# A change to a kernel

A Trainium2 kernel in raw Bass. Each change is traced through the code before it is run; then its result is given, and at the end why.

## The inputs

From the reference program:

~~~python
kernel_name = 'mk_conv_attn_hybrid_d2_conv_nchw128_1d9f73'
~~~

The reference program's inputs, by name, type and shape:

~~~text
x: float32 [4, 128, 64, 64]
L0_conv_pe: float32 [4096, 128]
L0_conv_norm_g: float32 [128]
L0_conv_norm_b: float32 [128]
L0_conv_conv1_w: float32 [128, 1, 3, 3]
L0_conv_conv1_b: float32 [128]
L0_conv_ca1_w: float32 [32, 128]
L0_conv_ca2_w: float32 [128, 32]
L0_conv_conv2_w: float32 [128, 1, 3, 3]
L0_conv_conv2_b: float32 [128]
L0_conv_head_w: float32 [1, 128]
L0_conv_head_b: float32 [1]
L0_conv_in_proj_w: float32 [512, 128]
L0_conv_conv1d_w: float32 [256, 4]
L0_conv_conv1d_b: float32 [256]
L0_conv_x_proj_w: float32 [40, 256]
L0_conv_dt_proj_w: float32 [256, 8]
L0_conv_dt_proj_b: float32 [256]
L0_conv_A_log: float32 [256, 16]
L0_conv_D: float32 [256]
L0_conv_out_proj_w: float32 [128, 256]
L1_attn_W_qkv: float32 [128, 384]
L1_attn_W_out: float32 [128, 128]
L1_attn_b_out: float32 [128]
L1_ffn_router_w: float32 [128, 8]
L1_ffn_router_b: float32 [8]
L1_ffn_expert_w: float32 [8, 128, 128]
L1_ffn_expert_b: float32 [8, 128]
~~~

## The kernel

This version passes the check below. Parts that the changes do not touch are left out, as marked.

~~~python
import numpy as np
import concourse.bass as bass
from concourse import mybir
from contextlib import ExitStack
F32, BF16, F16, I32 = mybir.dt.float32, mybir.dt.bfloat16, mybir.dt.float16, mybir.dt.int32
ALU, ACT, AX = mybir.AluOpType, mybir.ActivationFunctionType, mybir.AxisListType
B, C, H, W = 4, 128, 64, 64
L = H * W
PS = 4
NP_ = (H // PS) * (W // PS)
TT = NP_ // 128
OFF = PS * PS
NT = TT * OFF
DI, DS, DR, DC = 2 * C, 16, C // 16, 4
HD = DI // 128
CH = 512
NCH = L // CH
PW = W + 2
HEADS, DH = 4, 32
# ... lines 20 to 24 left out
class Chain:
    def __init__(self, eng, sem):
        self.eng, self.sem, self.n = eng, sem, 0
    def __call__(self, ins):
        self.n += 1
        ins.then_inc(self.sem, 1)
        self.eng.wait_ge(self.sem, self.n)
class Kernel:
# ... lines 33 to 40 left out
        self.wz = sb("wz", [128, DI])
        self.wx = sb("wx", [128, DI])
        self.taps = sb("taps", [128, HD, DC])
        self.xpw = sb("xpw", [128, HD, 128])
        self.dtw = sb("dtw", [128, DI])
        self.sel = sb("sel", [128, 32, 128], BF16)
# ... lines 47 to 72 left out
        self.R = sb("arena", [128, ARENA])
        self.ps = ctx.enter_context(nc.psum_tensor("ps", [128, 8 * CH], F32))
    def sem(self, name):
        if name not in self.sems:
            self.sems[name] = self.ctx.enter_context(self.nc.semaphore(name))
        return self.sems[name]
    def clear(self, but=0):
        nums = sorted(s.num for s in self.sems.values())
        self.nc.all_engine_barrier(sems_to_clear=range(nums[but], nums[-1] + 1))
    def ready_table(self, act, func, n):
        if n > 1:
            act.wait_ge(self.sem("table_ready"), n - 1)
        act.activation(self.small[:, S_WARM:S_WARM + 1], self.ones[:, 0:1], func).then_inc(self.sem("table_ready"), 1)
# ... lines 86 to 89 left out
    def bank(self, n, cols=CH, at=0):
        return self.ps[:, n * CH + at:n * CH + at + cols]
    def at(self, off, n):
        return self.R[:, off:off + n]
# ... lines 94 to 100 left out
    at = (t * PS + y) * n
    return tiles[:, at:at + n].rearrange("p (x h w) -> p x h w", x=PS, w=W // PS)
def setup(k):
    nc, w = k.nc, k.ins
    loaded, zeroed, built = k.sem("weights_loaded"), k.sem("zeroed"), k.sem("masks_built")
    pieces = []
# ... lines 107 to 109 left out
    for n, at in (("L0_conv_conv1d_b", C_CB), ("L0_conv_dt_proj_b", C_DTB), ("L0_conv_D", C_D)):
# ... lines 111 to 194 left out
    k.clear(but=1)
X_AT, PAD1_AT, PAD2_AT, FEAT_AT, SQ_AT, XT_AT, PE_AT, X1_AT, XP_AT, DIAG_AT = 39936, 4096, 8704, 13312, 17408, 21504, 25600, 29696, 33800, 37896
def score_and_sort(k, b):
# ... lines 198 to 203 left out
    S = k.small
# ... lines 205 to 217 left out
    csm, hmm, hre, amm, ca_s, sums, sq_s = (k.sem(n) for n in ("csum_ready", "hid_mm", "hid_relu", "att_mm", "att_ready", "channel_sums", "squares"))
# ... lines 219 to 458 left out
XC_AT, SZ_AT, DBC_AT, XI_AT = 0, 8192, 16384, 20480
STEPS_AT = 33792
def halves(t):
    return t.rearrange("p (h n) -> p h n", h=HD)
class Steps:
    def __init__(self, k, dt_banks):
        self.k, self.dt_banks = k, dt_banks
        at = [STEPS_AT]
# ... lines 467 to 470 left out
        self.ab, self.onep, self.rx = take(HD * CH), take(HD * CH), take(HD * CH)
        self.rest = take(CH)
        self.pieces = [take(CH // 2).bitcast(BF16) for _ in range(2)]
        self.end = at[0]
        self.dbc = k.at(DBC_AT, L)
        self.xc = k.at(XC_AT, HD * L).rearrange("p (h n) -> p h n", h=HD)
        (self.dt_mm, self.ab_s, self.e_s, self.w_s, self.m_s, self.ln_s, self.rx_s, self.sum_mm, self.dt_s, self.u_s, self.hi_s, self.mid_s,
         self.r_s, self.pc_s) = (k.sem(n) for n in (
             "dt_mm", "dt_abs", "dt_exp", "dt_onep", "dt_one_minus", "dt_ln", "dt_relu", "dt_sum_mm", "dt_ready", "u_ready", "high_ready",
             "middle_ready", "remainder", "pieces_ready"))
    def credit_first(self, eng):
        for s, n in ((self.dt_mm, HD), (self.ab_s, 2), (self.e_s, 1), (self.w_s, 1), (self.m_s, 1), (self.ln_s, 1), (self.rx_s, 2),
                     (self.sum_mm, HD), (self.dt_s, HD), (self.u_s, 1), (self.hi_s, 1), (self.mid_s, 1), (self.r_s, 1), (self.pc_s, 1)):
            eng.sem_inc(s, n)
    def tensor_dt(self, pe, c, h):
        k = self.k
        pe.matmul(k.bank(self.dt_banks[h]), k.dtw[:, h * 128:(h + 1) * 128], self.dbc[:, cols_of(c)], start=True, stop=True)\
            .then_inc(self.dt_mm, 1)
    def tensor_sum(self, pe, c, q, h, parts):
        k = self.k
        bank = k.bank(self.dt_banks[h])
        def add(t, n):
            return pe.matmul(bank, k.ident[:, :], halves(t)[:, h, :], start=n == 0, stop=n == 3)
        if 0 in parts:
            pe.wait_ge(self.rx_s, c * HD + HD)
            add(self.rx, 0)
        if 1 in parts:
            pe.wait_ge(self.e_s, c + 1)
            add(self.ab, 1)
        if 2 in parts:
            pe.wait_ge(self.m_s, c + 1)
            add(self.dt[q], 2)
        if 3 in parts:
            pe.wait_ge(self.ln_s, c + 1)
            add(self.onep, 3).then_inc(self.sum_mm, 1)
    def scalar_abs(self, act, c, h):
        k = self.k
        act.wait_ge(self.dt_mm, c * HD + (h + 1))
        bank, bias = k.bank(self.dt_banks[h]), k.cols[:, C_DTB + h:C_DTB + h + 1]
        act.activation(halves(self.ab)[:, h, :], bank, ACT.Abs, bias=bias).then_inc(self.ab_s, 1)
        act.activation(halves(self.rx)[:, h, :], bank, ACT.Relu, bias=bias).then_inc(self.rx_s, 1)
    def scalar_exp(self, act, c):
        act.wait_ge(self.ab_s, c * 2 + 2)
        act.activation(self.ab, self.ab, ACT.Exp, scale=-1.0).then_inc(self.e_s, 1)
    def scalar_one_plus(self, act, c):
        act.wait_ge(self.e_s, c + 1)
        act.activation(self.onep, self.ab, ACT.Identity, bias=self.k.cols[:, C_ONE:C_ONE + 1]).then_inc(self.w_s, 1)
    def scalar_one_minus(self, act, c, q):
        act.wait_ge(self.w_s, c + 1)
        act.activation(self.dt[q], self.onep, ACT.Identity, scale=-1.0, bias=self.k.cols[:, C_ONE:C_ONE + 1]).then_inc(self.m_s, 1)
    def scalar_log(self, act, c):
        act.wait_ge(self.w_s, c + 1)
        act.activation(self.onep, self.onep, ACT.Ln).then_inc(self.ln_s, 1)
    def scalar_dt(self, act, c, q, h):
        act.wait_ge(self.sum_mm, c * HD + (h + 1))
        act.activation(halves(self.dt[q])[:, h, :], self.k.bank(self.dt_banks[h]), ACT.Copy).then_inc(self.dt_s, 1)
    def scalar_high(self, act, c, q):
        act.activation(self.pieces[q][0:96, :], self.dbc[0:96, cols_of(c)], ACT.Copy).then_inc(self.hi_s, 1)
    def scalar_middle(self, act, c, q):
        act.wait_ge(self.r_s, c + 1)
        act.activation(self.pieces[q][0:64, :], self.rest[0:64, :], ACT.Copy).then_inc(self.mid_s, 1)
    def pool_wait(self, pool, sem, value):
        pool.wait_ge(sem, value)
        pool.sem_inc(self.k.sem("pool_waits_met"), 1)
    def pool_remainder(self, pool, c, q):
        self.pool_wait(pool, self.hi_s, c + 1)
        pool.tensor_tensor(self.rest[0:64, :], self.dbc[0:64, cols_of(c)], self.pieces[q][0:64, :], ALU.subtract).then_inc(self.r_s, 1)
    def pool_low(self, pool, c, q):
        self.pool_wait(pool, self.mid_s, c + 1)
        pool.tensor_tensor(self.pieces[q][0:32, :], self.rest[0:32, :], self.pieces[q][0:32, :], ALU.subtract).then_inc(self.pc_s, 1)
    def pool_u(self, pool, c, q):
# ... lines 542 to 548 stand in the diff
    sz = k.at(SZ_AT, HD * L).rearrange("p (h n) -> p h n", h=HD)
    dbc = k.at(DBC_AT, L)
# ... lines 551 to 590 stand in the diff
                    act.activation(xc[:, h, cols_of(c)], xc[:, h, cols_of(c)], ACT.Silu,
                                   bias=k.cols[:, C_CB + h:C_CB + h + 1]).then_inc(xc_s, 1)
# ... lines 593 to 636 stand in the diff
                        if t == 0:
                            dve.tensor_scalar(out, src, w, None, ALU.mult).then_inc(tap_s, 1)
# ... lines 639 to 656 stand in the diff
def scan(k):
    nc = k.nc
    B_BANK, C_BANK, X_BANK, DA_BANK, Y_BANK = 0, 1, 2, 3, 6
    steps = Steps(k, (X_BANK, X_BANK))
    xc = steps.xc
    sz = k.at(SZ_AT, HD * L).rearrange("p (h n) -> p h n", h=HD)
    low = [k.at(a, HD * CH) for a in range(DBC_AT + L, STEPS_AT, HD * CH)]
    dbx, hb = low[0:2], low[2:10]
    RING, LATE, CLATE = len(hb), 6, 2
    cs = [low[10 + i // 2][:, (i % 2) * CH:(i % 2 + 1) * CH] for i in range(4)]
# ... lines 667 to 681 stand in the diff
    lent_mm, lent_s, lent_dbx = (k.sem(n) for n in ("lent_b_mm", "lent_b_copied", "lent_dbx_ready"))
    da_ring = [p % 3 for p in range(HD * DS - 1)] + [1]
    def da(s, h):
        return k.bank(DA_BANK + da_ring[HD * s + h])
    def chunks(body, eng):
        for q in range(2):
            body(q, q, True)
        with eng.Fori(1, NCH // 2 - 1) as cc:
            for q in range(2):
                body(cc * 2 + q, q, True)
        body(NCH - 2, 0, True)
        body(NCH - 1, 1, False)
    def first(c):
        return isinstance(c, int) and c == 0
    with nc.Block() as block:
        @block.tensor
        def _(pe):
            def total(c, s):
                pe.wait_ge(hc_s, c * DS + (s + 1))
                if s == 0:
                    pe.wait_ge(fin_s, c + 1)
                    for h in range(HD):
                        pe.matmul(k.bank(Y_BANK + h), k.dmat[:, h, :], xc[:, h, cols_of(c)], start=True, stop=False)
                for h in range(HD):
                    last = pe.matmul(k.bank(Y_BANK + h), k.ident[:, :], halves(hb[s % RING])[:, h, :], start=False, stop=s == DS - 1)
                last.then_inc(y_mm, 1)
            def spread_c(c, s, q):
# ... lines 709 to 743 stand in the diff
                    if s >= CLATE:
                        spread_c(c, s - CLATE, q)
                    elif not first(c):
                        spread_c(c - 1, s - CLATE + DS, 1 - q)
                    if s >= LATE:
                        total(c, s - LATE)
                    elif not first(c):
                        total(c - 1, s - LATE + DS)
            chunks(body, pe)
            for s in range(DS - CLATE, DS):
                spread_c(NCH - 1, s, 1)
            for s in range(DS - LATE, DS):
                total(NCH - 1, s)
        @block.scalar
        def _(act):
            def copy_c(c, s):
                n = c * DS + s
                act.wait_ge(c_mm, n + 1)
# ... lines 762 to 773 stand in the diff
                    for h in range(HD):
                        back = 2 if s == 0 else 3
                        act.wait_ge(sc_s, c * (2 * DS) + (2 * s + h - back + 9))
                        act.activation(da(s, h), halves(dt[q])[:, h, :], ACT.Exp, scale=k.amat[:, h, s:s + 1]).then_inc(da_s, 1)
                        if h == 0:
                            act.wait_ge(sc_s, c * (2 * DS) + (2 * s + 6))
                            act.activation(k.hlast[:, (s - 2) % DS, :, :], halves(hb[(s - 2) % RING])[:, :, CH - 1:CH], ACT.Copy).then_inc(hl_s, 1)
                    if s >= CLATE:
# ... lines 782 to 809 stand in the diff
                copy_c(NCH - 1, s)
        @block.gpsimd
# ... lines 812 to 818 stand in the diff
                    if more or s < DS - 2:
# ... lines 820 to 836 stand in the diff
            pool.wait_ge(k.sem("h_zero"), 3)
            pool.sem_inc(hl_s, DS - 2)
            chunks(body, pool)
        @block.vector
        def _(dve):
            def inject(c, q, s):
                if s == 0:
# ... lines 844 to 850 stand in the diff
                dve.tensor_tensor(sz[:, :, cols_of(c)], k.bank(Y_BANK, 2 * CH).rearrange("p (h n) -> p h n", h=HD), sz[:, :, cols_of(c)],
                                  ALU.mult).then_inc(fin_s, 1)
            def body(c, q, more):
                inject(c, q, 0)
                for s in range(DS):
                    n = c * DS + s
# ... lines 857 to 873 stand in the diff
            dve.sem_inc(dbx_s, 1)
            dve.sem_inc(sc_s, 8)
            dve.sem_inc(fin_s, 1)
            steps.credit_first(dve)
            chunks(body, dve)
            finish(NCH - 1)
    k.clear()
T_AT = 20480
def unsort(k, b):
    nc = k.nc
# ... lines 884 to 887 left out
    with nc.Block() as block:
# ... lines 889 to 899 left out
        def _(pe):
            for i in range(NT):
                u, o = i // OFF, i % OFF
                for h in range(HD):
                    first = u * 128 * OFF + o
                    last = pe.matmul(k.ps[:, i * 128:(i + 1) * 128], y[:, h, first:first + 127 * OFF + 1:OFF], k.outw[:, h, :],
# ... lines 906 to 920 left out
        def _(act):
            for g in range(0, NT // 4):
                act.wait_ge(o_mm, g + 1)
                act.activation(om[:, g * CH:(g + 1) * CH], k.bank(g), ACT.Copy).then_inc(o_ev, 1)
# ... lines 925 to 937 left out
def normalize(k, dve, act, tn_at, x_at, eps):
    x, tn = k.at(x_at, L), k.at(tn_at, L)
    S = k.small
# ... lines 941 to 951 left out
    dve.tensor_scalar(rs, mv[:, :, 1], eps, None, ALU.add).then_inc(var_s, 1)
    dve.wait_ge(std_s, 1)
    dve.reciprocal(rs, rs).then_inc(st_s, 1)
    dve.wait_ge(st_s, NT + 1)
    for i in range(NT):
        dve.tensor_scalar(tn[:, i * 128:(i + 1) * 128], x[:, i * 128:(i + 1) * 128], mv[:, i, 0:1], rs[:, i:i + 1],
                          ALU.subtract, ALU.mult).then_inc(tn_s, 1)
TN_AT, TNT_AT = 24576, 28672
QF_AT, KF_AT, KH_AT, KL_AT, QH_AT, QL_AT = 0, 4096, 8192, 10240, 40960, 24576
QS_AT, KS_AT, V_AT, SUM_AT, RL_AT = 0, 32768, 16384, 26624, 43008
# ... lines 962 to 969 left out
def qkv(k):
# ... lines 971 to 980 left out
    S = k.small
# ... lines 982 to 987 left out
    with nc.Block() as block:
# ... lines 989 to 1018 left out
        def _(act):
# ... lines 1020 to 1023 left out
            for g in range(NG):
                act.wait_ge(tr, g + 1)
                act.activation(tnt[:, g * CH:(g + 1) * CH], k.bank(g), ACT.Copy).then_inc(tr_ev, 1)
            for m in (K_, Q_):
                for c in range(NCH):
                    act.wait_ge(mm, m * NCH + c + 1)
                    act.activation(full[m][:, c * CH:(c + 1) * CH], k.bank(c), ACT.Copy).then_inc(kept, 1)
# ... lines 1031 to 1035 left out
            for g in range(NG):
                act.wait_ge(vmm, g + 1)
                act.activation(v[:, g * CH:(g + 1) * CH], k.bank(g), ACT.Copy).then_inc(vev, 1)
            act.wait_ge(split_s, 3)
            for h in range(HEADS):
                act.wait_ge(q0_mm, h + 1)
                act.activation(qstack[:, h, 0:CH], k.bank(h), ACT.Copy).then_inc(k.sem("q0_stacked"), 1)
        @block.vector
        def _(dve):
            normalize(k, dve, None, TN_AT, T_AT, 1e-5)
            step = Chain(dve, k.sem("v_chain"))
            def split(m, a, b):
                step(dve.tensor_scalar(hi[m][:, a:b], full[m][:, a:b], sc[:, m:m + 1], None, ALU.mult))
                dve.scalar_tensor_tensor(lo[m][:, a:b], full[m][:, a:b], sc[:, m:m + 1], hi[m][:, a:b], ALU.mult, ALU.subtract)\
                    .then_inc(split_s, 1)
            for m in (K_, Q_):
# ... lines 1052 to 1060 left out
                step(dve.reciprocal(s, s))
                step(dve.scalar_tensor_tensor(x, x, s, s, ALU.mult, ALU.mult))
                step(dve.tensor_scalar(s, s, SPLIT, None, ALU.mult))
# ... lines 1064 to 1069 left out
            dve.tensor_tensor(u, mx[:, 0:1], mx[:, 1:2], ALU.mult).then_inc(root_s, 1)
            dve.wait_ge(umm, 1)
            dve.tensor_scalar(k.flag[0:1, 0:1], k.bank(4, 1)[0:1, :], (SAFE / SCALE) ** 2 / C, None, ALU.is_gt).then_inc(k.sem("flag"), 1)
        @block.sync
        def _(sp):
            sp.wait_ge(split_s, 1)
            stack_heads(k, sp, KS_AT, KH_AT, KL_AT, (0, 2), 0, L, stacked)
            sp.wait_ge(stacked, 4 * HEADS * 16)
    k.clear()
def staged_queries(k):
    return [k.at(QL_AT + i * 2 * CH, 2 * CH).bitcast(F16).rearrange("p (h n) -> p h n", h=HEADS) for i in range(2)]
def attend(k):
    qs, ks = (k.at(a, 2 * L).bitcast(F16).rearrange("p (h n) -> p h n", h=HEADS) for a in (QS_AT, KS_AT))
# ... lines 1083 to 1097 stand in the diff
    def tensor(pe):
        def ones_by(t, start, stop):
            for h in range(HEADS):
                last = pe.matmul(k.ps[32 * h:32 * h + 32, LS * CH:(LS + 1) * CH], k.ones[:, 0:32],
                                 t[h // 2][:, (h % 2) * CH:(h % 2 + 1) * CH], start=start, stop=stop, tile_position=(0, 32 * h))
# ... lines 1103 to 1110 stand in the diff
                last = pe.matmul(k.ps[32 * h:32 * h + 32, O * CH:(O + 1) * CH], v[:, j * 128 + 32 * h:j * 128 + 32 * h + 32],
# ... lines 1112 to 1121 stand in the diff
                    pe.wait_ge(exp_s, c * NPAIR + (p + (2 if p in (1, NPAIR - 1) else 1)))
                    for e in range(2):
                        h = 2 * a + e
                        for t in range(4):
                            last = pe.matmul(k.ps[32 * t:32 * t + 32, (2 * group[p] + e) * CH:(2 * group[p] + e + 1) * CH],
# ... lines 1127 to 1136 stand in the diff
                if j >= 5:
# ... lines 1138 to 1165 stand in the diff
                dve.wait_ge(exp_s, c * NPAIR + (p + 1 + 3))
                if p < 2:
                    dve.tensor_copy(acc[p % 2], probs[p % 8]).then_inc(acc_s, 1)
# ... lines 1169 to 1179 stand in the diff
    v, ao = k.at(V_AT, L), k.at(TNT_AT, L)
    probs = [k.at(8192 + i * 2 * CH, 2 * CH) for i in range(4)]
    mb = k.at(12288, HEADS * CH).rearrange("p (h n) -> p h n", h=HEADS)
    diag, mcol = k.at(14336, 128), k.small[:, 150:151]
    acc = [k.at(SUM_AT + i * 2 * CH, 2 * CH) for i in range(2)]
    rl = k.at(RL_AT, CH)
    NJ, NPAIR, NR = L // 128, 2 * (L // 128), HEADS * CH // 128
    row_mm, max_s, diag_s, spread_mm, mb_s, s_mm, shift_s, exp_s, pv_s, acc_s, l_mm, l_s, norm_s = (k.sem(n) for n in (
        "rows_mm", "max_ready", "diag_ready", "max_spread", "max_saved", "scores_mm", "shifted", "probs_ready", "pv_mm",
        "probs_summed", "sums_mm", "sums_inverse", "chunk_normed"))
    O, LS = 6, 7
    def tensor(pe):
        def weigh(c, j):
            pe.wait_ge(exp_s, c * NPAIR + (2 * j + 2))
            for h in range(HEADS):
                last = pe.matmul(k.ps[32 * h:32 * h + 32, O * CH:(O + 1) * CH], v[:, j * 128 + 32 * h:j * 128 + 32 * h + 32],
                                 probs[(2 * j + h // 2) % 4][:, (h % 2) * CH:(h % 2 + 1) * CH],
                                 start=j == 0, stop=j == NJ - 1, tile_position=(0, 32 * h))
            last.then_inc(pv_s, 1)
        pe.wait_ge(k.sem("q_rest"), 4 * HEADS * 16)
        with pe.Fori(0, NCH) as c:
            pe.wait_ge(norm_s, c + 1)
            for r in range(NR):
                h, i = r // 4, r % 4
                pe.wait_ge(mb_s, c * NR + (r + 1))
                for g in range(NCH):
                    last = pe.matmul(k.bank(g), qs[:, h, bass.ds(c * CH + 128 * i, 128)], ks[:, h, g * CH:(g + 1) * CH],
# ... lines 1207 to 1211 left out
            for j in range(NJ):
                for a in range(2):
# ... lines 1214 to 1219 left out
                    last.then_inc(s_mm, 1)
# ... lines 1221 to 1223 left out
            pe.wait_ge(acc_s, c * NPAIR + NPAIR)
# ... lines 1225 to 1227 left out
            last.then_inc(l_mm, 1)
    def scalar(act):
        with act.Fori(0, NCH) as c:
            for p in range(NPAIR):
                act.wait_ge(shift_s, c * NPAIR + (p + 1 + 3))
                act.activation(probs[p % 4], probs[p % 4], ACT.Exp, scale=SCALE / SPLIT ** 2).then_inc(exp_s, 1)
    def vector(dve):
        dve.sem_inc(mb_s, 1)
        dve.sem_inc(shift_s, 3)
        dve.sem_inc(pv_s, 2)
        dve.sem_inc(norm_s, 1)
        with dve.Fori(0, NCH) as c:
            for r in range(NR):
# ... lines 1241 to 1244 left out
                dve.tensor_scalar(diag, k.ident[:, :], mcol, None, ALU.mult).then_inc(diag_s, 1)
# ... lines 1246 to 1248 left out
            def add(p):
                dve.wait_ge(exp_s, c * NPAIR + (p + 1))
                if p < 2:
                    dve.tensor_copy(acc[p], probs[p % 4]).then_inc(acc_s, 1)
                else:
                    dve.wait_ge(acc_s, c * NPAIR + (p - 1))
                    dve.tensor_tensor(acc[p % 2], acc[p % 2], probs[p % 4], ALU.add).then_inc(acc_s, 1)
            for p in range(NPAIR):
                a = p % 2
                dve.wait_ge(s_mm, c * NPAIR + (p + 1))
                dve.wait_ge(pv_s, c * NJ + (p // 2 + 1))
                if p >= 4:
                    dve.wait_ge(acc_s, c * NPAIR + (p - 3))
# ... lines 1262 to 1267 left out
            dve.wait_ge(l_mm, c + 1)
            dve.reciprocal(rl, k.bank(LS)).then_inc(l_s, 1)
            dve.wait_ge(l_s, c + 1)
            dve.wait_ge(pv_s, c * NJ + (NJ + 2))
# ... lines 1272 to 1274 left out
def attention_out(k):
    nc = k.nc
    t1, ao, ot = k.at(T_AT, L), k.at(TNT_AT, L), k.at(0, L)
# ... lines 1278 to 1302 left out
def attention(k):
    guarded, bounded = attend_guarded(k), attend(k)
    with k.nc.Block() as block:
        @block.sync
        def _(sp):
# ... lines 1308 to 1310 left out
            qs = k.at(QS_AT, 2 * L).bitcast(F16).rearrange("p (h n) -> p h n", h=HEADS)
            for c in range(1, NCH):
                if c >= 3:
                    sp.wait_ge(k.sem("scores_mm"), (c - 1) * 2 * (L // 128))
# ... lines 1315 to 1362 left out
        step = i + hb
        if step == 0:
            return e + 1
        before = HE + NE * (step - 1)
# ... lines 1367 to 1492 left out
    k.clear(but=1)
# ... lines 1494 to 1527 left out
~~~

## The check

Each version is built for the chip and then run in the instruction-level simulator with its race detector on. The run must end, and the outputs must be finite and agree with the reference within bounds. A version can fail by a data race, a semaphore race, a deadlock, NaN or inf, wrong values, a read of memory that it has not written, or a refusal by the build. The simulator fills memory that was never written with NaN and refuses most reads of bytes that still belong to an earlier tile.

## Change 1, to the kernel above

~~~diff
--- before.py
+++ after.py
@@ -542,7 +542,7 @@
         self.pool_wait(pool, self.dt_s, c * HD + HD)
         pool.tensor_tensor(halves(self.u[q]), halves(self.dt[q]), self.xc[:, :, cols_of(c)], ALU.mult).then_inc(self.u_s, 1)
 def project(k):
-    steps = Steps(k, (5, 6))
+    steps = Steps(k, (7, 7))
     nc = k.nc
     x1 = k.at(X1_AT, L)
     xc = k.at(XC_AT, HD * L).rearrange("p (h n) -> p h n", h=HD)
@@ -551,40 +551,48 @@
     xi = k.at(XI_AT, HD * (DC - 1 + L)).rearrange("p (h n) -> p h n", h=HD)
     xi_mm, z_mm, xp_mm, xi_ev, z_ev, xp_ev, tap_s, xc_s = (k.sem(n) for n in (
         "xi_mm", "z_mm", "xproj_mm", "xi_ready", "z_ready", "dbc_ready", "taps_added", "xc_ready"))
+    XI_BANK, Z_BANK, DBC_BANK, AHEAD = (0, 5), 2, 4, 2
     with nc.Block() as block:
         @block.tensor
         def _(pe):
+            def inproj_x(c):
+                for h in range(HD):
+                    if c >= AHEAD:
+                        pe.wait_ge(xi_ev, (c - AHEAD) * HD + (h + 1))
+                    pe.matmul(k.bank(XI_BANK[c % 2] + h), k.wx[:, h * 128:(h + 1) * 128], x1[:, cols_of(c)], start=True, stop=True).then_inc(xi_mm, 1)
+            def inproj_z(c):
+                for h in range(HD):
+                    if c >= 1:
+                        pe.wait_ge(z_ev, (c - 1) * HD + (h + 1))
+                    pe.matmul(k.bank(Z_BANK + h), k.wz[:, h * 128:(h + 1) * 128], x1[:, cols_of(c)], start=True, stop=True).then_inc(z_mm, 1)
             def xproj(c):
                 pe.wait_ge(xc_s, c * HD + HD)
-                pe.wait_ge(xp_ev, c + 1)
+                if c >= 1:
+                    pe.wait_ge(xp_ev, c)
                 for h in range(HD):
-                    last = pe.matmul(k.bank(4), k.xpw[:, h, :], xc[:, h, cols_of(c)], start=h == 0, stop=h == HD - 1)
+                    last = pe.matmul(k.bank(DBC_BANK), k.xpw[:, h, :], xc[:, h, cols_of(c)], start=h == 0, stop=h == HD - 1)
                 last.then_inc(xp_mm, 1)
-            def inproj(c):
-                for h in range(HD):
-                    pe.wait_ge(xi_ev, c * HD + (h + 1))
-                    pe.matmul(k.bank(h), k.wx[:, h * 128:(h + 1) * 128], x1[:, cols_of(c)], start=True, stop=True).then_inc(xi_mm, 1)
-                for h in range(HD):
-                    pe.wait_ge(z_ev, c * HD + (h + 1))
-                    pe.matmul(k.bank(2 + h), k.wz[:, h * 128:(h + 1) * 128], x1[:, cols_of(c)], start=True, stop=True).then_inc(z_mm, 1)
-            inproj(0)
-            for c in range(1, NCH):
-                inproj(c)
-                xproj(c - 1)
+            for c in range(AHEAD):
+                inproj_x(c)
+            for c in range(NCH):
+                if c + AHEAD < NCH:
+                    inproj_x(c + AHEAD)
+                inproj_z(c)
                 if c == 2:
-                    pe.wait_ge(xp_ev, 2)
-                    for h in range(HD):
-                        steps.tensor_dt(pe, 0, h)
-                if c == 5:
-                    for h in range(HD):
-                        steps.tensor_sum(pe, 0, 0, h, (0, 1, 2, 3))
+                    pe.wait_ge(xp_ev, 1)
+                    steps.tensor_dt(pe, 0, 0)
+                if c == 3:
+                    pe.wait_ge(steps.rx_s, 1)
+                    steps.tensor_dt(pe, 0, 1)
+                if c >= 1:
+                    xproj(c - 1)
             xproj(NCH - 1)
         @block.scalar
         def _(act):
             def keep_xi(c):
                 for h in range(HD):
                     act.wait_ge(xi_mm, c * HD + (h + 1))
-                    act.activation(xi[:, h, cols_of(c, CH, DC - 1)], k.bank(h), ACT.Copy).then_inc(xi_ev, 1)
+                    act.activation(xi[:, h, cols_of(c, CH, DC - 1)], k.bank(XI_BANK[c % 2] + h), ACT.Copy).then_inc(xi_ev, 1)
             def silu_x(c):
                 for h in range(HD):
                     act.wait_ge(tap_s, c * (HD * DC) + (HD * (DC - 1) + h + 1))
@@ -593,44 +601,43 @@
             def silu_z(c):
                 for h in range(HD):
                     act.wait_ge(z_mm, c * HD + (h + 1))
-                    act.activation(sz[:, h, cols_of(c)], k.bank(2 + h), ACT.Silu).then_inc(z_ev, 1)
+                    act.activation(sz[:, h, cols_of(c)], k.bank(Z_BANK + h), ACT.Silu).then_inc(z_ev, 1)
             def keep_dbc(c):
                 act.wait_ge(xp_mm, c + 1)
-                act.activation(dbc[:, cols_of(c)], k.bank(4), ACT.Copy).then_inc(xp_ev, 1)
-            for s, n in ((xi_ev, HD), (z_ev, HD), (xp_ev, 1)):
-                act.sem_inc(s, n)
-            def body(c):
+                act.activation(dbc[:, cols_of(c)], k.bank(DBC_BANK), ACT.Copy).then_inc(xp_ev, 1)
+            def first_softplus():
+                k.ready_table(act, ACT.Exp, 1)
+                steps.scalar_exp(act, 0)
+                steps.scalar_one_plus(act, 0)
+                steps.scalar_one_minus(act, 0, 0)
+                steps.scalar_log(act, 0)
+                k.ready_table(act, ACT.Silu, 2)
+            for c in range(AHEAD):
                 keep_xi(c)
-                silu_x(c - 1)
+            for c in range(NCH):
+                if c + AHEAD < NCH:
+                    keep_xi(c + AHEAD)
+                if c >= 1:
+                    silu_x(c - 1)
                 silu_z(c)
-                keep_dbc(c - 1)
-            keep_xi(0)
-            silu_z(0)
-            body(1)
-            act.wait_ge(xp_ev, 2)
-            steps.scalar_high(act, 0, 0)
-            body(2)
-            steps.scalar_middle(act, 0, 0)
-            body(3)
-            k.ready_table(act, ACT.Exp, 1)
-            for h in range(HD):
-                steps.scalar_abs(act, 0, h)
-            steps.scalar_exp(act, 0)
-            steps.scalar_one_plus(act, 0)
-            steps.scalar_one_minus(act, 0, 0)
-            steps.scalar_log(act, 0)
-            k.ready_table(act, ACT.Silu, 2)
-            for c in range(4, NCH):
-                body(c)
-                if c == 6:
-                    for h in range(HD):
-                        steps.scalar_dt(act, 0, 0, h)
+                if c == 2:
+                    steps.scalar_abs(act, 0, 0)
+                if c == 3:
+                    steps.scalar_abs(act, 0, 1)
+                    steps.scalar_middle(act, 0, 0)
+                if c >= 1:
+                    keep_dbc(c - 1)
+                if c == 1:
+                    act.wait_ge(xp_ev, 1)
+                    steps.scalar_high(act, 0, 0)
+                if c == 4:
+                    first_softplus()
             silu_x(NCH - 1)
             keep_dbc(NCH - 1)
         @block.vector
         def _(dve):
             def convolve(c):
-                dve.wait_ge(xi_ev, c * HD + (2 * HD))
+                dve.wait_ge(xi_ev, c * HD + HD)
                 for t in range(DC):
                     for h in range(HD):
                         src, w, out = xi[:, h, cols_of(c, CH, t)], k.taps[:, h, t:t + 1], xc[:, h, cols_of(c)]
@@ -639,18 +646,28 @@
                         else:
                             dve.wait_ge(tap_s, c * (HD * DC) + (HD * (t - 1) + h + 1))
                             dve.scalar_tensor_tensor(out, src, w, out, ALU.mult, ALU.add).then_inc(tap_s, 1)
+            def first_steps():
+                step, dt = Chain(dve, k.sem("first_steps")), steps.dt[0]
+                dve.wait_ge(steps.m_s, 1)
+                step(dve.tensor_tensor(dt, steps.ab, dt, ALU.add))
+                dve.wait_ge(steps.ln_s, 1)
+                step(dve.tensor_tensor(dt, steps.onep, dt, ALU.add))
+                dve.wait_ge(steps.rx_s, HD)
+                step(dve.tensor_tensor(dt, dt, steps.rx, ALU.add))
+                dve.wait_ge(xc_s, HD)
+                dve.tensor_tensor(halves(steps.u[0]), halves(dt), xc[:, :, 0:CH], ALU.mult).then_inc(steps.u_s, 1)
             dve.memset(xi[:, :, 0:DC - 1], 0.0).then_inc(k.sem("xi_pad"), 1)
             dve.wait_ge(k.sem("xi_pad"), 1)
-            with dve.Fori(0, NCH) as c:
+            with dve.Fori(0, NCH - 1) as c:
                 convolve(c)
+            first_steps()
+            convolve(NCH - 1)
         @block.gpsimd
         def _(pool):
             for p in steps.pieces:
                 pool.memset(p[96:128, :], 0.0).then_inc(k.sem("p_zero"), 1)
             steps.pool_remainder(pool, 0, 0)
             steps.pool_low(pool, 0, 0)
-            steps.pool_wait(pool, xc_s, HD)
-            steps.pool_u(pool, 0, 0)
     k.clear()
 def cols_of(c, n=CH, at=0):
     return slice(c * n + at, (c + 1) * n + at) if isinstance(c, int) else bass.ds(c * n + at, n)
@@ -667,15 +684,15 @@
     bs = [low[12][:, i * CH:(i + 1) * CH] for i in range(2)]
     dbp = [k.at(steps.end + i * HD * CH, HD * CH) for i in range(2)]
     assert steps.end + 2 * HD * CH <= ARENA
-    LOANED = {6: (2, 1), 10: (3, 4), 15: (11, 11)}
-    loans = sorted(LOANED)
-    spread_at = {LOANED[p][0]: p for p in loans}
-    inject_at = {LOANED[p][1]: p for p in loans}
+    EARLY, SOON, LATER = 3, 6, 10
+    loans = (EARLY, SOON, LATER)
     NL, OWN = len(loans), DS - len(loans)
     def owned(s):
         return s - sum(p < s for p in loans)
     def lent(c, p):
         return c * NL + loans.index(p)
+    def lent_buffer(buffers, q, p):
+        return buffers[(q + loans.index(p)) % 2]
     dt, u, pieces, dt_s, u_s, rx_s, pc_s = steps.dt, steps.u, steps.pieces, steps.dt_s, steps.u_s, steps.rx_s, steps.pc_s
     b_mm, c_mm, y_mm, da_s, dbx_s, sc_s, hl_s, hc_s, cs_s, fin_s = (k.sem(n) for n in (
         "b_mm", "c_mm", "y_mm", "da_ready", "dbx_ready", "scan_done", "hlast_saved", "hc_ready", "c_copied", "chunk_done"))
@@ -709,35 +726,46 @@
                 if s >= 1 or not first(c):
                     pe.wait_ge(cs_s, c * DS + s)
                 pe.matmul(k.bank(C_BANK), k.sel[:, DS + s, :], pieces[q], start=True, stop=True).then_inc(c_mm, 1)
+            def lend(c, q, p):
+                pe.matmul(k.bank(X_BANK), k.sel[:, p, :], pieces[q], start=True, stop=True).then_inc(lent_mm, 1)
             def side(c, q, s, more):
-                if more and s == 0:
-                    if not first(c):
-                        pe.wait_ge(lent_s, c * NL)
+                if first(c) and s == 0:
+                    lend(0, 0, EARLY)
+                    pe.wait_ge(lent_s, lent(0, EARLY) + 1)
+                    lend(0, 0, SOON)
+                if s == 4:
+                    if more:
+                        pe.wait_ge(rx_s, c * HD + 2 * HD)
+                    else:
+                        pe.wait_ge(lent_s, lent(c, SOON) + 1)
+                    lend(c, q, LATER)
+                if not more:
+                    return
+                if s == 0:
+                    pe.wait_ge(lent_s, lent(c, SOON) + 1)
                     steps.tensor_dt(pe, c + 1, 0)
-                if more and s == 1:
+                if s == 2:
                     pe.wait_ge(rx_s, c * HD + (HD + 1))
                     steps.tensor_dt(pe, c + 1, 1)
-                if s in spread_at:
-                    p = spread_at[s]
-                    if loans.index(p) == 0 and more:
-                        pe.wait_ge(rx_s, c * HD + 2 * HD)
-                    elif loans.index(p) == NL - 1 and more:
-                        pe.wait_ge(dt_s, c * HD + 2 * HD)
-                    else:
-                        pe.wait_ge(lent_s, lent(c, p))
-                    pe.matmul(k.bank(X_BANK), k.sel[:, p, :], pieces[q], start=True, stop=True).then_inc(lent_mm, 1)
-                if more and s in (4, 5, 6):
-                    if s == 4:
-                        pe.wait_ge(lent_s, lent(c, loans[1]) + 1)
-                    steps.tensor_sum(pe, c + 1, 1 - q, 0, {4: (0, 1), 5: (2,), 6: (3,)}[s])
-                if more and s in (8, 9):
-                    if s == 8:
+                if s in (6, 7, 8):
+                    if s == 6:
+                        pe.wait_ge(lent_s, lent(c, LATER) + 1)
+                    steps.tensor_sum(pe, c + 1, 1 - q, 0, {6: (0, 1), 7: (2,), 8: (3,)}[s])
+                if s in (10, 11):
+                    if s == 10:
                         pe.wait_ge(dt_s, c * HD + (HD + 1))
-                    steps.tensor_sum(pe, c + 1, 1 - q, 1, {8: (0, 1), 9: (2, 3)}[s])
+                    steps.tensor_sum(pe, c + 1, 1 - q, 1, {10: (0, 1), 11: (2, 3)}[s])
+                if s == 13:
+                    pe.wait_ge(dt_s, c * HD + 2 * HD)
+                    pe.wait_ge(pc_s, c + 2)
+                    lend(c + 1, 1 - q, EARLY)
+                if s == 15:
+                    pe.wait_ge(lent_s, lent(c + 1, EARLY) + 1)
+                    lend(c + 1, 1 - q, SOON)
             def body(c, q, more):
                 pe.wait_ge(pc_s, c + 1)
                 for s in range(DS):
-                    if s not in LOANED:
+                    if s not in loans:
                         pe.wait_ge(dbx_s, c * OWN + (owned(s) + 1))
                         pe.matmul(k.bank(B_BANK), k.sel[:, s, :], pieces[q], start=True, stop=True).then_inc(b_mm, 1)
                     side(c, q, s, more)
@@ -762,12 +790,11 @@
                 if s >= 4 or not first(c):
                     act.wait_ge(hc_s, n - 3)
                 act.activation(cs[s % 4], k.bank(C_BANK), ACT.Copy).then_inc(cs_s, 1)
-            def copy_lent(c, p):
+            def copy_lent(c, q, p):
                 act.wait_ge(lent_mm, lent(c, p) + 1)
-                i = loans.index(p)
-                if i or not first(c):
-                    act.wait_ge(lent_dbx, lent(c, p) - (1 if i else 0))
-                act.activation(bs[i % 2], k.bank(X_BANK), ACT.Copy).then_inc(lent_s, 1)
+                if p == LATER or not first(c):
+                    act.wait_ge(lent_dbx, lent(c, p) - 1)
+                act.activation(lent_buffer(bs, q, p), k.bank(X_BANK), ACT.Copy).then_inc(lent_s, 1)
             def body(c, q, more):
                 act.wait_ge(dt_s, c * HD + HD)
                 for s in range(DS):
@@ -782,28 +809,36 @@
                         copy_c(c, s - CLATE)
                     elif not first(c):
                         copy_c(c - 1, s - CLATE + DS)
-                    if s in spread_at:
-                        copy_lent(c, spread_at[s])
+                    if first(c) and s == 0:
+                        copy_lent(0, 0, EARLY)
+                        copy_lent(0, 0, SOON)
+                    if s == 4:
+                        copy_lent(c, q, LATER)
                     if not more:
                         continue
-                    if s < HD:
-                        steps.scalar_abs(act, c + 1, s)
+                    if s == 0:
+                        steps.scalar_abs(act, c + 1, 0)
+                    if s == 1:
+                        steps.scalar_high(act, c + 1, 1 - q)
                     if s == 2:
+                        steps.scalar_abs(act, c + 1, 1)
+                    if s == 3:
                         steps.scalar_exp(act, c + 1)
-                    if s == 3:
+                    if s == 4:
                         steps.scalar_one_plus(act, c + 1)
-                    if s == 4:
+                    if s == 5:
                         steps.scalar_one_minus(act, c + 1, 1 - q)
-                    if s == 5:
+                        steps.scalar_middle(act, c + 1, 1 - q)
+                    if s == 6:
                         steps.scalar_log(act, c + 1)
-                    if s == 6:
-                        steps.scalar_high(act, c + 1, 1 - q)
-                    if s == 7:
+                    if s == 8:
                         steps.scalar_dt(act, c + 1, 1 - q, 0)
-                    if s == 8:
-                        steps.scalar_middle(act, c + 1, 1 - q)
-                    if s == 10:
+                    if s == 11:
                         steps.scalar_dt(act, c + 1, 1 - q, 1)
+                    if s == 13:
+                        copy_lent(c + 1, 1 - q, EARLY)
+                    if s == 15:
+                        copy_lent(c + 1, 1 - q, SOON)
             act.wait_ge(k.sem("h_zero"), 3)
             chunks(body, act)
             for s in range(DS - CLATE, DS):
@@ -812,7 +847,14 @@
         def _(pool):
             def wait(sem, value):
                 steps.pool_wait(pool, sem, value)
+            def inject_lent(c, q, p):
+                wait(u_s, c + 1)
+                wait(lent_s, lent(c, p) + 1)
+                pool.tensor_tensor(halves(lent_buffer(dbp, q, p)), halves(u[q]), lent_buffer(bs, q, p).unsqueeze(1).broadcast_to([128, HD, CH]),
+                                   ALU.mult).then_inc(lent_dbx, 1)
             def body(c, q, more):
+                if first(c):
+                    inject_lent(0, 0, EARLY)
                 for s in range(DS):
                     wait(sc_s, c * (2 * DS) + (2 * s + 2 + 8))
                     wait(cs_s, c * DS + (s + 1))
@@ -820,17 +862,20 @@
                         wait(hl_s, c * DS + (s + 3 + DS - 2))
                     pool.tensor_tensor(halves(hb[s % RING]), halves(hb[s % RING]), cs[s % 4].unsqueeze(1).broadcast_to([128, HD, CH]),
                                        ALU.mult).then_inc(hc_s, 1)
-                    if s in inject_at:
-                        p = inject_at[s]
-                        wait(lent_s, lent(c, p) + 1)
-                        pool.tensor_tensor(halves(dbp[loans.index(p) % 2]), halves(u[q]), bs[loans.index(p) % 2].unsqueeze(1).broadcast_to([128, HD, CH]),
-                                           ALU.mult).then_inc(lent_dbx, 1)
-                    if more and s == 6:
+                    if s == 1:
+                        inject_lent(c, q, SOON)
+                    if s == 5:
+                        inject_lent(c, q, LATER)
+                    if not more:
+                        continue
+                    if s == 2:
                         steps.pool_remainder(pool, c + 1, 1 - q)
-                    if more and s == 8:
+                    if s == 6:
                         steps.pool_low(pool, c + 1, 1 - q)
-                    if more and s == 9:
+                    if s == 11:
                         steps.pool_u(pool, c + 1, 1 - q)
+                    if s == 14:
+                        inject_lent(c + 1, 1 - q, EARLY)
             for last in hb[RING - 2:RING]:
                 pool.memset(halves(last)[:, :, CH - 1:CH], 0.0).then_inc(k.sem("h_zero"), 1)
             pool.memset(k.hlast[:, 0:DS - 2, :, :], 0.0).then_inc(k.sem("h_zero"), 1)
@@ -844,7 +889,7 @@
                     dve.wait_ge(u_s, c + 1)
                 dve.wait_ge(b_mm, c * OWN + (owned(s) + 1))
                 dve.wait_ge(sc_s, c * (2 * DS) + (2 * s + 6))
-                dve.tensor_tensor(halves(dbx[owned(s) % 2]), halves(u[q]), k.bank(B_BANK).unsqueeze(1).broadcast_to([128, HD, CH]),
+                dve.tensor_tensor(halves(dbx[(q + owned(s)) % 2]), halves(u[q]), k.bank(B_BANK).unsqueeze(1).broadcast_to([128, HD, CH]),
                                   ALU.mult).then_inc(dbx_s, 1)
             def finish(c):
                 dve.wait_ge(y_mm, c * DS + DS)
@@ -857,17 +902,17 @@
                     dve.wait_ge(hl_s, n + (DS - 3))
                     if s >= RING or not first(c):
                         dve.wait_ge(y_mm, n - (RING - 1))
-                    if s in LOANED:
+                    if s in loans:
                         dve.wait_ge(lent_dbx, lent(c, s) + 1)
-                        injected = dbp[loans.index(s) % 2]
+                        injected = lent_buffer(dbp, q, s)
                     else:
                         dve.wait_ge(dbx_s, c * OWN + (owned(s) + 2))
-                        injected = dbx[owned(s) % 2]
+                        injected = dbx[(q + owned(s)) % 2]
                     for h in range(HD):
                         dve.wait_ge(da_s, c * (2 * DS) + (2 * s + h + 1))
                         dve.tensor_tensor_scan(halves(hb[s % RING])[:, h, :], da(s, h), halves(injected)[:, h, :],
                                                k.hlast[:, s, h, :], ALU.mult, ALU.add).then_inc(sc_s, 1)
-                        if h == 0 and s < DS - 1 and s + 1 not in LOANED:
+                        if h == 0 and s < DS - 1 and s + 1 not in loans:
                             inject(c, q, s + 1)
                     if s == LATE - 2 and not first(c):
                         finish(c - 1)
@@ -1083,15 +1128,17 @@
     q_now, staged_s = staged_queries(k), [k.sem("q_even_staged"), k.sem("q_odd_staged")]
     v, ao = k.at(V_AT, L), k.at(TNT_AT, L)
     probs = [k.at(8192 + i * 2 * CH, 2 * CH) for i in range(8)]
-    acc = [k.at(SUM_AT + i * 2 * CH, 2 * CH) for i in range(2)]
+    sums = [[k.at(at + i * 2 * CH, 2 * CH) for i in range(2)] for at in (SUM_AT, QH_AT)]
     rl = k.at(RL_AT, CH)
     NJ, NPAIR = L // 128, 2 * (L // 128)
-    s_mm, exp_s, pv_s, acc_s, l_mm, l_s, norm_s = (k.sem(n) for n in (
-        "scores_mm", "probs_ready", "pv_mm", "probs_summed", "sums_mm", "sums_inverse", "chunk_normed"))
+    s_mm, exp_s, pv_s, acc_s, l_mm, l_s, o_s, norm_s = (k.sem(n) for n in (
+        "scores_mm", "probs_ready", "pv_mm", "probs_summed", "sums_mm", "sums_inverse", "output_kept", "chunk_normed"))
     O, LS = 6, 7
     group = [p % 3 for p in range(NPAIR - 1)] + [1]
     direct = [j for j in range(NJ) if j % 6 == 5]
     NA = NPAIR - 2 * len(direct)
+    def first(c):
+        return isinstance(c, int) and c == 0
     def summed(c, p):
         before, p = (0, p + NPAIR) if p < 0 else (NA, p)
         return c * NA + (before + sum(i // 2 not in direct for i in range(p + 1)))
@@ -1103,8 +1150,10 @@
             return last
         def weigh(c, j):
             pe.wait_ge(exp_s, c * NPAIR + (2 * j + 2 + 3))
-            if j == 0:
-                pe.wait_ge(norm_s, c + 1)
+            if j == 0 and not first(c):
+                pe.wait_ge(o_s, c)
+            if j == direct[0] and not first(c):
+                pe.wait_ge(l_s, c)
             if j in direct:
                 ones_by([probs[(2 * j + a) % 8] for a in range(2)], j == direct[0], False)
             for h in range(HEADS):
@@ -1112,10 +1161,10 @@
                                  probs[(2 * j + h // 2) % 8][:, (h % 2) * CH:(h % 2 + 1) * CH],
                                  start=j == 0, stop=j == NJ - 1, tile_position=(0, 32 * h))
             last.then_inc(pv_s, 1)
-        def finish(c):
+        def finish(c, q):
             pe.wait_ge(acc_s, summed(c, NPAIR - 1))
-            ones_by(acc, False, True).then_inc(l_mm, 1)
-        def body(c, queries, first):
+            ones_by(sums[q], False, True).then_inc(l_mm, 1)
+        def body(c, q, queries):
             for j in range(NJ):
                 for a in range(2):
                     p = 2 * j + a
@@ -1127,10 +1176,10 @@
                                              ks[:, h, j * 128 + 32 * t:j * 128 + 32 * t + 32], queries[:, h, :],
                                              start=True, stop=True, tile_position=(0, 32 * t))
                     last.then_inc(s_mm, 1)
-                    if p == 1 and not first:
+                    if p == 1 and not first(c):
                         weigh(c - 1, NJ - 1)
-                    if p == 2 and not first:
-                        finish(c - 1)
+                    if p == 4 and not first(c):
+                        finish(c - 1, 1 - q)
                 if j in (3, 4):
                     weigh(c, 2 * j - 6)
                     weigh(c, 2 * j - 5)
@@ -1138,28 +1187,41 @@
                     weigh(c, j - 1)
         def staged(c, i, n):
             pe.wait_ge(staged_s[i], n * 16)
-            body(c, q_now[i], False)
-        body(0, qs[:, :, 0:CH], True)
+            body(c, i, q_now[i])
+        body(0, 0, qs[:, :, 0:CH])
         with pe.Fori(0, NCH // 2 - 1) as cc:
             staged(cc * 2 + 1, 1, cc + 1)
             staged(cc * 2 + 2, 0, cc + 1)
         staged(NCH - 1, 1, NCH // 2)
         weigh(NCH - 1, NJ - 1)
-        finish(NCH - 1)
+        finish(NCH - 1, (NCH - 1) % 2)
     def scalar(act):
-        act.sem_inc(exp_s, 3)
-        k.ready_table(act, ACT.Exp, 1)
-        with act.Fori(0, NCH) as c:
+        def keep_output(c):
+            act.wait_ge(pv_s, c * NJ + (NJ + 4))
+            act.activation(ao[:, cols_of(c)], k.bank(O), ACT.Copy).then_inc(o_s, 1)
+        def body(c):
             for p in range(NPAIR):
                 act.wait_ge(s_mm, c * NPAIR + (p + 1))
                 act.wait_ge(pv_s, c * NJ + (p // 2 + 1))
                 act.wait_ge(acc_s, summed(c, p - 8))
                 act.activation(probs[p % 8], k.bank(2 * group[p], 2 * CH), ACT.Exp, scale=SCALE / SPLIT ** 2).then_inc(exp_s, 1)
+                if p == 2 and not first(c):
+                    keep_output(c - 1)
+        act.sem_inc(exp_s, 3)
+        k.ready_table(act, ACT.Exp, 1)
+        body(0)
+        with act.Fori(1, NCH) as c:
+            body(c)
+        keep_output(NCH - 1)
     def vector(dve):
-        dve.sem_inc(pv_s, 4)
-        dve.sem_inc(acc_s, NA)
-        dve.sem_inc(norm_s, 1)
-        with dve.Fori(0, NCH) as c:
+        def divide(c):
+            dve.wait_ge(l_mm, c + 1)
+            dve.reciprocal(rl, k.bank(LS)).then_inc(l_s, 1)
+            dve.wait_ge(l_s, c + 1)
+            dve.wait_ge(o_s, c + 1)
+            dve.tensor_tensor(ao[:, cols_of(c)], ao[:, cols_of(c)], rl, ALU.mult).then_inc(norm_s, 1)
+        def body(c, q):
+            acc = sums[q]
             for p in range(NPAIR):
                 if p // 2 in direct:
                     continue
@@ -1169,11 +1231,16 @@
                 else:
                     dve.wait_ge(acc_s, summed(c, p) - 2)
                     dve.tensor_tensor(acc[p % 2], acc[p % 2], probs[p % 8], ALU.add).then_inc(acc_s, 1)
-            dve.wait_ge(l_mm, c + 1)
-            dve.reciprocal(rl, k.bank(LS)).then_inc(l_s, 1)
-            dve.wait_ge(l_s, c + 1)
-            dve.wait_ge(pv_s, c * NJ + (NJ + 4))
-            dve.tensor_tensor(ao[:, bass.ds(c * CH, CH)], k.bank(O), rl, ALU.mult).then_inc(norm_s, 1)
+                if p == 5 and not first(c):
+                    divide(c - 1)
+        dve.sem_inc(pv_s, 4)
+        dve.sem_inc(acc_s, NA)
+        body(0, 0)
+        with dve.Fori(0, NCH // 2 - 1) as cc:
+            body(cc * 2 + 1, 1)
+            body(cc * 2 + 2, 0)
+        body(NCH - 1, 1)
+        divide(NCH - 1)
     return tensor, scalar, vector
 def attend_guarded(k):
     qs, ks = (k.at(a, 2 * L).bitcast(F16).rearrange("p (h n) -> p h n", h=HEADS) for a in (QS_AT, KS_AT))
~~~

### Trace

1. Hunks in order.
   - `project`: `Steps(k, (7, 7))`. x projections use banks 0,1 / 5,6, z uses 2,3, dbc uses 4. Credits on `xi_ev`, `z_ev`, `xp_ev` go. The first softplus is summed by DVE in `first_steps`, which also makes `u[0]`.
   - `scan`: loans become (3, 6, 10), lent and owned buffers alternate by `q`, side work moves to new steps, and EARLY/SOON are lent one chunk ahead.
   - `attend`: two accumulator pairs (`SUM_AT`, `QH_AT`). ACT copies bank O into `ao`, and DVE divides one chunk late. New sem `output_kept`; credit on `norm_s` goes.

2. Do the project banks stay protected without credits? `inproj_x(2)` waits `xi_ev` >= 1, 2, which chunk 0's copies give. `inproj_x(7)` waits 11, 12, chunk 5's copies, and both use banks 5,6. z at c=1 waits `z_ev` 1, 2. `xproj(1)` waits `xp_ev` 1. `convolve(c)` waits `c * HD + HD`: 2 at c=0, 16 at c=7, exactly the copies of its chunk. Protected.

3. Is there a cycle in project? At c=2, PE does x(4), z(2), waits `xp_ev` 1 (ACT `keep_dbc(0)` at c=1), runs dt(0,0), then `xproj(1)`. ACT does silu_x(1), silu_z(2), abs(0,0), then `keep_dbc(1)`, the same order. At c=3, PE waits `rx_s` 1 before rewriting bank 7, and ACT gave it at c=2. `scalar_middle` waits `r_s`, which needs only `hi_s` from c=1. DVE has finished chunks 0 to 6 before `first_steps`, and ACT's softplus at c=4 needs nothing from convolution 7. `silu_x(7)` comes after. No cycle.

4. Is the first softplus complete? `ab`=e, `onep`=1+e and then its log, `dt`=1-(1+e), `rx`=relu. DVE adds `ab` after `m_s`, `onep` after `ln_s` and `rx` after `rx_s` 2, with a `Chain` wait between adds. This is the sum that the four identity matmuls formed. The Trainium skill's VectorE page says back-to-back DVE operations do not make a read-after-write safe; each link waits. `m_s` follows ACT's own wait on `e_s`, so `ab` has landed. `u[0]` waits `xc_s` 2. `k.clear()` precedes scan, which credits `dt_s` 2 and `u_s` 1.

5. Owned buffers: `OWN` = 13 is odd, so `(q + owned(s)) % 2` alternates across chunks. Step 15 is now owned, index 12, buffer 1-q' relative to the next chunk's q', and next s=0 takes q'. Its `sc_s` wait is 32c+6 against credit 8, so steps up to 14 have ended; index 11 (s=14) was the last user of q'. In a middle trip, inject(s+1) asks for real count 2s, steps up to s-1. Closed.

6. Lent buffers: lent number 3c+i has parity q+i. `copy_lent` waits `lent_dbx` >= number-1, so number-2 has been consumed. For numbers 0 and 1 no wait is needed; number 2 waits 1; number 3 waits 2. For `dbp`, SOON(c) at pool s=1 replaces LATER(c-1), scanned at step 10. LATER(c) at s=5 replaces EARLY(c), scanned at 3. EARLY(c+1) at s=14 replaces SOON(c), scanned at 6. Pool's `sc_s` wait covers each.

7. Bank 2 in a middle chunk runs:
   - s=0: after `lent_s` SOON, dt h0.
   - s=2: real `rx_s` 2c+1, dt h1.
   - s=4: real 2c+2, LATER.
   - s=6: after its copy, sum h0, ending at 8.
   - s=10: after `dt_s`, sum h1.
   - s=13: after the second `dt_s`, EARLY(c+1).
   - s=15: after its copy, SOON(c+1).

   In chunk 7, SOON's copy guards LATER; EARLY and SOON came from chunk 6. One owner at a time.

8. Is `scalar_high(c + 1, 1 - q)` at s=1 too early? PE still reads `pieces[1-q]` at s=0 and 1 for C steps 14 and 15 of chunk c-1, and the function has no wait. In ACT's body, `copy_c(c - 1, 15)` precedes it at s=1 and waits `c_mm` for that very matmul. The Trainium skill's tensor engine page states that MATMULs complete in program order, so earlier B and lent reads have ended too. The doubt closes.

9. Can scan stall?
   - ACT s=5 waits `r_s`, from pool s=2. Pool s=2 needs `cs_s` of C step 2 (ACT s=4), `hl_s` real 5 (ACT steps 0 to 4) and `hi_s` (ACT s=1). Available.
   - PE s=13 waits real `pc_s` c+1 from pool s=6, which needs ACT step 8.
   - Pool s=14 needs ACT step 0 of the next chunk. That needs `dt_s` from ACT s=11 and scan 15; it does not need pool 14. ACT's next need of EARLY injected is s=4, DVE's is scan 3.

   `ab`, `rx`, `onep` are overwritten after `sum_mm` was waited for by `scalar_dt`.

10. Attend bank O: `weigh(c, 0)` at PE j=3 waits `o_s` c. ACT's `keep_output(c - 1)` follows p=2 and waits `pv_s` 16(c-1)+20 with credit 4, all 16 weighs. The last is issued after PE p=1. ACT's p=2 needs only scores 2. No cycle.

11. Bank LS: direct j are 5 and 11. `finish(c-1)` is at p=4; `weigh(c,5)` at j=6 waits `l_s` c, from DVE's divide at p=5 (not a direct pair). Its multiply waits `o_s`. `sums[1-q]` is rewritten in chunk c+1 only after divide(c-1) waited `l_mm`. For c=7 the tail runs `finish(7, 1)` and `divide(7)`.

12. Space at `QH_AT`: the pair spans 40960 to 43008, ending where `rl` starts. `KS` ends at 40960. Does the query stacking still read QH? DVE writes it first in chunk 1, after exp, after scores, after `staged_s[1]`. The staged copy takes stacked query data that `q_rest` delivers, and its destination covers QL, another source of the stack. The sync lines before staging are left out; the printed dependence makes staging follow the stack.

13. Are the loop forms sound? ACT runs body(0), then Fori(1, 8); DVE and PE run 0, three pairs, 7, so parities agree. `summed` keeps credit 28, and `norm_s` has no printed waiter left in this variant. The new operands of ACT and DVE are SBUF or PSUM reads and fp32 SBUF writes, all legal.

14. Every count traced closes. The riskiest new access is the second accumulator pair over `QH_AT`, closed by `pe.wait_ge(staged_s[i], n * 16)` with part of its chain in left-out lines; next is the early write of `pieces`, closed by `copy_c`'s `c_mm` wait. The forecast is a pass.

Verdict before the run: it passes the check (chance of passing: 83 in 100).

### Result

The version passed the check. It also gave the right result on a Trainium2 chip.

## Why change 1 passed

A near version failed with a data race:

~~~text
RaceCondition: Single-core race (core 0)
WRITE(arena) without proper synchronization with prior op READ(arena) which is DVE instruction #300, but this WRITE is only synchronized with DVE instructions through #299.
[cut]
~~~

From that version to this one:

~~~diff
--- before.py
+++ after.py
@@ -890,5 +890,5 @@
                 dve.wait_ge(b_mm, c * OWN + (owned(s) + 1))
                 dve.wait_ge(sc_s, c * (2 * DS) + (2 * s + 6))
-                dve.tensor_tensor(halves(dbx[owned(s) % 2]), halves(u[q]), k.bank(B_BANK).unsqueeze(1).broadcast_to([128, HD, CH]),
+                dve.tensor_tensor(halves(dbx[(q + owned(s)) % 2]), halves(u[q]), k.bank(B_BANK).unsqueeze(1).broadcast_to([128, HD, CH]),
                                   ALU.mult).then_inc(dbx_s, 1)
             def finish(c):
@@ -908,5 +908,5 @@
                     else:
                         dve.wait_ge(dbx_s, c * OWN + (owned(s) + 2))
-                        injected = dbx[owned(s) % 2]
+                        injected = dbx[(q + owned(s)) % 2]
                     for h in range(HD):
                         dve.wait_ge(da_s, c * (2 * DS) + (2 * s + h + 1))
~~~

The weakest place is DVE's `dbx` pair at a chunk boundary. `OWN` is 13, so with `dbx[owned(s) % 2]` step 15 (owned index 12) and the next chunk's step 0 (index 0) both take `dbx[0]`. The next `inject(c, q, 0)` waits `c * (2 * DS) + 6`. Less the credit of 8 that is 32c-2 real scans, which ends with step 14 of the chunk before. The scans of step 15 are not covered.

With `dbx[(q + owned(s)) % 2]`, step 15 takes buffer `q` and the next step 0 takes `1 - q`. The last reader of `1 - q` is step 14 (index 11), which the wait covers.

The near version differs only in these two index expressions. Its message has a WRITE of `arena` ordered through DVE #299 but not after the READ #300. Likely #299 is step 14's second scan and #300 step 15's first; the message does not name the writer.

The old kernel used `owned(s) % 2` safely, because step 15 was in `LOANED`: index 12 was step 14, inside the wait. Moving the loans to 3, 6 and 10 removed that.

The deciding rule comes from the code and the message: DVE's refill of a two-slot buffer must be ordered, by a wait or an explicit drain, after the slot's last reader. The VectorE page adds that DVE's DRAIN does not make a same-engine read-after-write safe. The near version on a chip: not run.

The trace in hindsight. The forecast was right. Step 5 decided it: parity from the odd `OWN`, and a wait that reaches step 14, the slot's last user.

Step 10 is false in "16(c-1)+20" and "all 16 weighs": `NJ` is 32, so the wait is 32(c-1)+36, for all 32. Its "needs only scores 2" is false too: ACT at p=2 also waits real `pv_s` 32c-2 and real `acc_s` 54(c-1)+50.

Step 11 is false in "direct j are 5 and 11": they are 5, 11, 17, 23 and 29. Step 13 is false in "credit 28": `NA` is 54.

Step 12's link from staging back to `q_rest` rested on left-out lines and a guess. The pass reports no race on `QH_AT` or on the early `pieces` write.

To carry over. When a change moves which steps of a chunk use a two-slot buffer, and the number of users per chunk is odd, work out the slots of the last user and of the next chunk's first, and recount whether the rewrite's wait reaches that slot's last reader.
